# A change to a kernel

A Trainium2 kernel in Tile for eight cores. Each change is traced through the code before it is run; then its result is given, and at the end why.

## The inputs

From the reference program:

~~~python
kernel_name = 'mk_adaln_attn_ffn_d1_seqx_r8_5ad9c4'
~~~

The reference program's inputs, by name, type and shape, before any split over the cores:

~~~text
x: bfloat16 [128, 32, 256]
cond_2048: bfloat16 [128, 256]
L0_cond_rms_weight: bfloat16 [256]
L0_cond_Wk: bfloat16 [256, 256]
L0_cond_Wo: bfloat16 [256, 256]
L0_cond_ln_gamma: bfloat16 [256]
L0_cond_ln_beta: bfloat16 [256]
L0_attn_W_attn: bfloat16 [256, 768]
L0_attn_b_attn: bfloat16 [768]
L0_attn_W_proj: bfloat16 [256, 256]
L0_attn_b_proj: bfloat16 [256]
L0_cond2_W_ih: bfloat16 [256, 768]
L0_cond2_W_hh: bfloat16 [256, 768]
L0_cond2_b_ih: bfloat16 [768]
L0_cond2_b_hh: bfloat16 [768]
L0_ffn_weight: bfloat16 [256, 256]
L0_ffn_scale_weight: bfloat16 [256]
L0_ffn_bias: bfloat16 [256]
~~~

## The kernel

This version passes the check below. Parts that the changes do not touch are left out, as marked.

~~~python
import numpy as np
import ml_dtypes
from concourse import bass, mybir
BF = mybir.dt.bfloat16
F32 = mybir.dt.float32
AF = mybir.ActivationFunctionType
OP = mybir.AluOpType
AX = mybir.AxisListType
ROUNDS = [(0, 8), (8, 8), (16, 16)]
CHUNKS = [(0, 8), (8, 8), (16, 8), (24, 4), (28, 3), (31, 1)]
def input_shard_spec():
    return {"x": (("core_a", "core_b", "hbm"), None, None)}
# ... lines 13 to 20 left out
def _consts():
# ... lines 22 to 24 left out
    first = {"BS": (p // 4 == c32), "I128": (p == c128)}
    key, m = p % 32, 2.0 ** (-(8.0 / 32) * 1)
    val = np.where(key <= c32, (key - c32) * m, -30000.0).astype(np.float32)
    hi = val.astype(ml_dtypes.bfloat16).astype(np.float32)
# ... lines 29 to 31 left out
    second = {
# ... lines 33 to 35 left out
        "G4": (p // 32 == c128 // 32),
        "ONE32": (p // 32 == c32 // 8),
        "BB": np.where(p < 32, hi, np.where((p < 64) & (key <= c32), val - hi, 0.0)),
        "SEL": sel,
    }
    f = {
        "GM": (p // 8 == c128 // 8),
        "MS": (p % 8 == c[:, :8]),
        "MH": np.where((p // 8) % 4 == c[:, :4], 8.0 ** -0.5, 0.0),
        "MR": (p // 32 == c[:, :4]),
# ... lines 46 to 49 left out
def kernel(tc, ins, outs):
# ... lines 51 to 56 left out
    cf_d = nc.inline_tensor(a3, name="c_f32")
    ET = mybir.EngineType
    with (
        tc.sbuf_pool(name="w", bufs=1) as W,
        tc.sbuf_pool(name="st", bufs=2) as ST,
        tc.psum_pool(name="ps", bufs=1) as PS,
        tc.manual_schedule(engines={ET.PE, ET.Activation, ET.DVE, ET.Pool}),
    ):
        def bank(i, shape=(128, 512), dt=F32):
            return PS.tile(list(shape), dt, tag="b%d" % i, name="b%d" % i)
        def mm(o, l, r, start, stop=True, tp=None):
            nc.tensor.matmul(o, l, r, start=start, stop=stop, skip_group_check=True, tile_position=tp)
        xt = W.tile([128, 4, 256], BF, name="xt")
        c1 = W.tile([128, a1.shape[1]], BF, name="c1")
        c2 = W.tile([128, a2.shape[1]], BF, name="c2")
        cf = W.tile([128, a3.shape[1]], F32, name="cf")
        wk = W.tile([128, 2, 256], BF, name="wk")
        wo = W.tile([128, 2, 256], BF, name="wo")
        watt = W.tile([128, 2, 768], BF, name="watt")
        wproj = W.tile([128, 2, 256], BF, name="wproj")
        wih = W.tile([128, 2, 768], BF, name="wih")
        whh = W.tile([128, 2, 768], BF, name="whh")
        wff = W.tile([128, 2, 256], BF, name="wff")
        wrow = W.tile([2, 128], BF, name="wrow")
        qrow = W.tile([2, 128], BF, name="qrow")
        vrow = W.tile([14, 128], BF, name="vrow")
        brow = W.tile([128, 768], BF, name="brow")
        frow = W.tile([128, 256], BF, name="frow")
        h0r = W.tile([16, 256], BF, name="h0r")
        def wview(n):
            return ins[n].rearrange("(k p) n -> p k n", p=128)
        def rows(n):
            return ins[n].rearrange("(n p) -> n p", p=128)
        def row(n):
            return ins[n].rearrange("(o n) -> o n", o=1)
        zt = W.tile([128, 512], BF, name="zt")
        nc.vector.memset(zt[:], 0.0)
        nc.sync.dma_start(out=xt[:], in_=x.rearrange("(g b) t e -> (b t) g e", g=4))
        nc.scalar.dma_start(out=c1[:], in_=c1_d[:, :])
        nc.sync.dma_start(out=wk[:], in_=wview("L0_cond_Wk"))
        nc.gpsimd.dma_start(out=wrow[:], in_=rows("L0_cond_rms_weight"))
        nc.gpsimd.dma_start(out=qrow[:], in_=cond[1:2, :].rearrange("o (n p) -> (o n) p", p=128))
        nc.sync.dma_start(out=cf[:], in_=cf_d[:, :])
        nc.scalar.preload_act_table_set("natural_log_exp_and_others")
        nc.sync.dma_start(out=wo[:], in_=wview("L0_cond_Wo"))
        nc.sync.dma_start(out=c2[:], in_=c2_d[:, :])
        nc.sync.dma_start(out=watt[:], in_=wview("L0_attn_W_attn"))
        for i, (n, k) in enumerate((("L0_cond_ln_gamma", 2), ("L0_cond_ln_beta", 2), ("L0_attn_b_attn", 6),
                                    ("L0_attn_b_proj", 2), ("L0_ffn_scale_weight", 2))):
            o = (0, 2, 4, 10, 12)[i]
            nc.gpsimd.dma_start(out=vrow[o:o + k, :], in_=rows(n))
        nc.vector.memset(brow[:], 0.0)
        nc.vector.memset(frow[:], 0.0)
        RR = [W.tile([128, 64], F32, name="R%d" % i) for i in range(2)]
        for r in RR:
            nc.vector.memset(r[:], 0.0)
        nc.sync.dma_start(out=wproj[:], in_=wview("L0_attn_W_proj"))
        nc.sync.dma_start(out=wih[:], in_=wview("L0_cond2_W_ih"))
        nc.sync.dma_start(out=whh[:], in_=wview("L0_cond2_W_hh"))
        nc.gpsimd.dma_start(out=wff[:], in_=wview("L0_ffn_weight"))
        nc.sync.dma_start(out=brow[0:1, :], in_=row("L0_cond2_b_ih"))
        nc.sync.dma_start(out=brow[1:2, :], in_=row("L0_cond2_b_hh"))
        nc.sync.dma_start(out=frow[0:1, :], in_=row("L0_ffn_bias"))
        pid = nc.sync.partition_id()
        nc.sync.dma_start(out=h0r[:], in_=cond[bass.ds(pid * 16, 16), :])
        def C(k):
            src, (o, n) = (c1, o1[k]) if k in o1 else (c2, o2[k])
            return src[:, o:o + n]
        def Cf(k):
            o, n = o3[k]
            return cf[:, o:o + n]
        I128 = C("I128")
        wb = bank(3)
        def warm(n, cols=512):
            for _ in range(n):
                mm(wb[:, 0:cols], zt[:, 0:128], zt[:, 0:cols], start=True)
        whq = W.tile([128, 2, 768], BF, name="whq")
        whn = W.tile([128, 2, 768], BF, name="whn")
        wfs = W.tile([128, 2, 256], BF, name="wfs")
        for dst, gate, f in ((whq, 0, 0.25), (whq, 1, 0.5), (whq, 2, 0.125), (whn, 0, -0.5), (whn, 2, -0.25)):
# ... lines 137 to 162 stand in the diff
        for kk in range(2):
            mm(kp[:, 0:256], brT[:, kk, :], wkT[:, kk, :], start=(kk == 0))
# ... lines 165 to 171 stand in the diff
        vv = bank(5)
        for hk in range(2):
            for ok in range(2):
                mm(vv[:, hk:hk + 1], wk[:, ok, hk * 128:(hk + 1) * 128], wq[:, ok:ok + 1],
                   start=(hk == 0 and ok == 0))
        vvs = W.tile([128, 2], BF, name="vvs")
# ... lines 178 to 184 stand in the diff
        rr = W.tile([128, 1], F32, name="rr")
        nc.scalar.activation(lr[:], ssq[:], AF.Ln, scale=1.0 / 256, bias=Cf("EPS"))
        nc.scalar.activation(rr[:], lr[:], AF.Exp, scale=-0.5)
        sr = W.tile([128, 8], F32, name="sr")
# ... lines 189 to 196 stand in the diff
        for kk in range(2):
            mm(bwp[:, 0:256], brT[:, kk, :], woT[:, kk, :], start=(kk == 0))
        nm = W.tile([128, 1], F32, name="nm")
        nc.vector.tensor_reduce(nm[:], sp[:, 0:8], axis=AX.X, op=OP.max, negate=True)
        ee = W.tile([128, 8], F32, name="ee")
        den = W.tile([128, 1], F32, name="den")
        es = W.tile([128, 1], F32, name="es")
        nc.scalar.activation(ee[:], sp[:, 0:8], AF.Exp, bias=nm[:], accum_out=den[:])
        nc.scalar.activation(es[:], sc[:], AF.Exp, bias=nm[:])
        brWo = W.tile([128, 256], BF, name="brWo")
        nc.vector.tensor_copy(brWo[:], bwp[:, 0:256])
        xp = [bank(4 + g) for g in range(4)]
        for g in range(4):
            mm(xp[g][:, 0:256], I128, xt[:, g, :], start=True)
        rden = W.tile([128, 1], F32, name="rden")
        nc.vector.reciprocal(rden[:], den[:])
        brWoS = W.tile([128, 256], BF, name="brWoS")
        nc.vector.tensor_scalar(brWoS[:], brWo[:], es[:], rden[:], op0=OP.mult, op1=OP.mult)
        TM = C("TM")
        mv = W.tile([128, 4, 2], F32, name="mv")
        bs = W.tile([128, 4, 6], F32, name="bs")
        lv = W.tile([128, 4], F32, name="lv")
        rs = W.tile([128, 4], F32, name="rs")
        nmr = W.tile([128, 4], F32, name="nmr")
        xh = W.tile([128, 4, 256], BF, name="xh")
        for g in range(4):
            mm(xp[g][:, 0:256], TM[:, g * 128:(g + 1) * 128], brWoS[:], start=False)
        vp = bank(2, (128, 1024), BF)
        nc.tensor.transpose(vp[:, 0:14], vrow[:], I128[:14, :14])
        warm(4)
        def rstd(p):
            s = slice(2 * p, 2 * p + 2)
            nc.scalar.activation(lv[:, s], mv[:, s, 1], AF.Ln, bias=Cf("EPS"))
            nc.scalar.activation(rs[:, s], lv[:, s], AF.Exp, scale=-0.5)
        def nmr_dve(g):
            s = slice(g, g + 1)
            nc.vector.scalar_tensor_tensor(nmr[:, s], mv[:, g, 0:1], -1.0, rs[:, s], op0=OP.mult, op1=OP.mult)
        def xh_act(g):
            s = slice(g, g + 1)
            nc.scalar.activation(xh[:, g, :], xp[g][:, 0:256], AF.Identity, bias=nmr[:, s], scale=rs[:, s])
# ... lines 237 to 258 stand in the diff
        nc.vector.tensor_copy(vc[:], vp[:, 0:14])
        bag(1)
# ... lines 261 to 274 stand in the diff
        x1_half(0)
        xh_tr(2)
        xh_tr(3)
        x1_half(1)
# ... lines 279 to 286 stand in the diff
                mm(dst[hf][:, cs], watt[:, kk, off + hf * 128: off + 128 + hf * 128], x1T[:, kk, cs],
                   start=(kk == 0 and h == 0))
        qk_mm(pk, 256, 0, 0)
        qk_mm(pk, 256, 1, 0)
        qk_mm(pk, 256, 0, 1)
        qk_mm(pk, 256, 1, 1)
# ... lines 293 to 325 stand in the diff
                    for r in range(4):
# ... lines 327 to 338 stand in the diff
        P = [W.tile([128, 32, 4, nq], BF, name="P%d" % r) for r, (q0, nq) in enumerate(ROUNDS)]
        Pf = [p[:].rearrange("p f j q -> p (f j q)") for p in P]
        S, dgs, mxs = {}, {}, {}
        def s_bias(r, i, bk):
            q0, nq = ROUNDS[r]
            S[r, i] = bank(bk)
            mm(S[r, i][:].rearrange("p (f q) -> p f q", q=nq), I32R,
               C("BB")[:, q0:q0 + nq].unsqueeze(1).to_broadcast([128, 512 // nq, nq]), start=True)
        def s_mm(r, i):
            q0, nq = ROUNDS[r]
            n = 4 * nq
            for k in range(512 // n):
                f = i * (512 // n) + k
                mm(S[r, i][:, k * n:(k + 1) * n], kbd[:, f // 16, f % 16, :, :].rearrange("p h k -> p (h k)"),
                   qx[r][:, f, :, :].rearrange("p j q -> p (j q)"), start=False)
        def smax(r, i, part=None):
            if (r, i) not in mxs:
                mxs[r, i] = W.tile([128, 16], BF, name="mx%d%d" % (r, i))
            gs = slice(0, 16) if part is None else slice(part * 8, part * 8 + 8)
            nc.vector.tensor_reduce(mxs[r, i][:, gs], S[r, i][:].rearrange("p (b q) -> p b q", q=32)[:, gs, :],
                                    axis=AX.X, op=OP.max, apply_transpose=True, negate=True)
        def sdg(r, i, eng):
            dg = ST.tile([128, 32, 16], BF, name="dg", bufs=4)
            (nc.gpsimd if eng == "p" else nc.vector).tensor_tensor(
                dg[:], mxs[r, i][:].unsqueeze(1).to_broadcast([128, 32, 16]),
                I32X.rearrange("p (q b) -> p q b", b=16), op=OP.mult)
            dgs[r, i] = dg
        def g4(r, i):
            mm(S[r, i][:].rearrange("p (b q) -> p b q", q=32), C("G4"),
# ... lines 368 to 378 stand in the diff
        def su_mm(r, bk):
            q0, nq = ROUNDS[r]
            SU_[r] = bank(bk)
            for j in range(4):
                mm(SU_[r][32 * j:32 * j + 32, 0:32 * nq].rearrange("p (f q) -> p f q", q=nq), C("ONE32"),
                   P[r][:, :, j, :], start=True, tp=(0, 32 * j))
        def at_mm(r, hf, bk=None):
            q0, nq = ROUNDS[r]
            if bk is not None:
                AT[r] = bank(bk)
            for b in range(16):
                for j in range(4):
                    u = b * 8 + hf * 4 + j
                    f = hf * 16 + b
                    mm(AT[r][32 * j:32 * j + 32, f * nq:(f + 1) * nq], vbd[:, u, :, :].rearrange("p h d -> p (h d)"),
                       P[r][:, f, j, :], start=(b == 0 and hf == 0), tp=(0, 32 * j))
        def rinv_act(r):
            n = 32 * ROUNDS[r][1]
            ls = W.tile([128, n], F32, name="ls%d" % r)
# ... lines 398 to 431 stand in the diff
                nc.vector.tensor_scalar(dst, src, bp[:, ok:ok + 1], None, op0=OP.add)
        SEL = C("SEL")
        hs = W.tile([128, 2, 512], BF, name="hs")
        gbk = {}
        def ones(i, n):
            return SEL[:, i:i + 1].to_broadcast([128, n]).rearrange("p (s b) -> p s b", b=16)
        def gate_bias(gate, k, bk):
            gbk[gate, k] = bank(bk)
            v = gbk[gate, k][:].rearrange("p (s m b) -> p s m b", m=2, b=16)
            for m in range(2):
                mm(v[:, :, m, :], brow[:, gate * 256 + m * 128:gate * 256 + m * 128 + 128], ones(2, 256), start=(m == 0))
        def gate_x(gate, k, s0, ns, ms=(0, 1)):
            v = gbk[gate, k][:].rearrange("p (s m b) -> p s m b", m=2, b=16)
            t0 = (k * 16 + s0) * 16
            for m in ms:
                for kk in range(2):
                    mm(v[:, s0:s0 + ns, m, :], wih[:, kk, gate * 256 + m * 128:gate * 256 + m * 128 + 128],
                       xnT[:, kk, t0:t0 + ns * 16].rearrange("p (s b) -> p s b", b=16), start=False)
        def pair_view(k):
            return gbk[2, k][:].rearrange("p (s m b two) -> p s m b two", m=2, b=16, two=2)
        def pair_bias(k, bk):
            gbk[2, k] = bank(bk)
            for m in range(2):
                w = brow[:, 512 + m * 128:512 + m * 128 + 128]
                mm(pair_view(k)[:, :, m, :, 0], w, ones(1, 128), start=(m == 0))
                mm(pair_view(k)[:, :, m, :, 1], w, ones(3, 128), start=False)
        def pair_x(k):
            for m in range(2):
# ... lines 460 to 542 stand in the diff
                           sems=len(CHUNKS)) as cc:
            fill = {e: {t: [] for t in range(34)} for e in "pav"}
            def at(e, t, f, *a):
                fill[e][t].append(lambda: f(*a))
# ... lines 547 to 611 stand in the diff
                nc.sync.dma_start(out=out[:, t0:t0 + tn, :], in_=every[ci][:])
            for ci, (tb, te) in enumerate(((20, 21), (22, 23), (24, 25), (27, 28), (30, 31))):
                at("p", tb, ffn_begin, ci)
                at("p", te, ffn_mm, ci)
                at("a", te, ffn_out, ci, False)
            hprev, qcur, nu = h0[:], h0q, None
            for t in range(32):
                rb, zb, pb = gbk[0, t // 16], gbk[1, t // 16], gbk[2, t // 8]
                def rcol(bk):
                    return bk[:].rearrange("p (s m b) -> p s m b", m=2, b=16)[:, t % 16]
                pcol = pb[:].rearrange("p (s m b two) -> p s m b two", m=2, b=16, two=2)[:, t % 8]
                def wsl(g, m):
                    return slice(g * 256 + m * 128, g * 256 + m * 128 + 128)
                def rec(g, w, src, kk):
                    for m in range(2):
                        if g == 2:
                            mm(pcol[:, m], w[:, kk, wsl(2, m)],
                               src[:, kk, :].unsqueeze(2).to_broadcast([128, 16, 2]), start=False)
                        else:
                            mm(rcol(rb if g == 0 else zb)[:, m, :], w[:, kk, wsl(g, m)], src[:, kk, :], start=False)
                for g in (0, 2):
                    for kk in range(2):
                        rec(g, whq, qcur, kk)
                if nu is not None:
                    for kk in range(2):
                        rec(0, whn, nu, kk)
                    for kk in range(2):
                        rec(2, whn, nu, kk)
                for kk in range(2):
                    rec(1, whq, hprev, kk)
                R = RR[t % 2]
                nc.scalar.activation(R[:].rearrange("p (mb two) -> p mb two", two=2)[:, :, 1],
                                     rcol(rb).rearrange("p m b -> p (m b)"), AF.Tanh, scale=0.5)
                run("p", t)
                Z = ST.tile([128, 2, 16], F32, name="Z")
                nc.scalar.activation(Z[:], rcol(zb), AF.Tanh, scale=0.5)
                sca = ST.tile([128, 32], F32, name="sca")
# ... lines 649 to 655 stand in the diff
                    N.append(n)
                run("a", t)
                q = ST.tile([128, 2, 16], BF, name="q")
                nc.vector.scalar_tensor_tensor(q[:], Z[:], 1.0, hprev, op0=OP.add, op1=OP.mult)
                nuf = ST.tile([128, 2, 16], BF, name="nuf")
                for m in range(2):
                    nc.vector.scalar_tensor_tensor(nuf[:, m, :], Z[:, m, :], -1.0, N[m][:], op0=OP.add, op1=OP.mult)
                hnew = hs[:, :, t * 16:(t + 1) * 16]
                nc.vector.scalar_tensor_tensor(hnew, q[:], 0.5, nuf[:], op0=OP.mult, op1=OP.subtract)
                run("v", t)
                qcur, nu, hprev = q, nuf, hnew
            ci = len(CHUNKS) - 1
            ffn_begin(ci)
            ffn_mm(ci)
            ffn_out(ci, True)
~~~

## The check

Each version is built for the chip and then run in the instruction-level simulator with its race detector on. The run must end, and the outputs must be finite and agree with the reference within bounds. A version can fail by a data race, a semaphore race, a deadlock, NaN or inf, wrong values, a read of memory that it has not written, or a refusal by the build. The simulator fills memory that was never written with NaN and refuses most reads of bytes that still belong to an earlier tile. Tile gives a tile its slot at its first write; tiles of one tag take their slots in the order in which the code first writes them, while other ready work may be reordered; a deadlock over slots is found when the kernel is built.

## Change 1, to the kernel above

~~~diff
--- before.py
+++ after.py
@@ -137,26 +137,26 @@
             gs = slice(gate * 256, gate * 256 + 256)
             nc.gpsimd.tensor_scalar(dst[:, :, gs], whh[:, :, gs], f, 1.0, op0=OP.mult, op1=OP.mult)
         warm(5)
-        brp = bank(0)
+        brp = [bank(kk) for kk in range(2)]
         for kk in range(2):
             for g in range(4):
-                mm(brp[:, kk * 128 + g * 32: kk * 128 + g * 32 + 32],
-                   xt[:, g, kk * 128:(kk + 1) * 128], C("BS"), start=(kk == 0 and g == 0))
+                mm(brp[kk][:, g * 32: g * 32 + 32],
+                   xt[:, g, kk * 128:(kk + 1) * 128], C("BS"), start=(g == 0))
         brT = W.tile([128, 2, 128], BF, name="brT")
-        nc.vector.tensor_copy(brT[:, 0, :], brp[:, 0:128])
-        nc.scalar.copy(brT[:, 1, :], brp[:, 128:256])
+        nc.vector.tensor_copy(brT[:, 0, :], brp[0][:, 0:128])
+        nc.scalar.copy(brT[:, 1, :], brp[1][:, 0:128])
         wkT = W.tile([128, 2, 256], BF, name="wkT")
         woT = W.tile([128, 2, 256], BF, name="woT")
-        def transpose_w(src, tag):
-            tp = bank(tag, (128, 1024), BF)
+        def transpose_w(src, tags):
+            tps = [bank(tag, (128, 1024), BF) for tag in tags]
             for hk in range(2):
                 for ok in range(2):
-                    nc.tensor.transpose(tp[:, hk * 256 + ok * 128: hk * 256 + ok * 128 + 128],
+                    nc.tensor.transpose(tps[hk][:, ok * 128: ok * 128 + 128],
                                         src[:, ok, hk * 128:(hk + 1) * 128], I128)
-            return tp
-        tpw = transpose_w(wk, 7)
-        nc.vector.tensor_copy(wkT[:, 0, :], tpw[:, 0:256])
-        nc.scalar.copy(wkT[:, 1, :], tpw[:, 256:512])
+            return tps
+        tpw = transpose_w(wk, (7, 6))
+        nc.vector.tensor_copy(wkT[:, 0, :], tpw[0][:, 0:256])
+        nc.scalar.copy(wkT[:, 1, :], tpw[1][:, 0:256])
         wqr = W.tile([2, 128], BF, name="wqr")
         nc.vector.tensor_mul(wqr[:], wrow[:], qrow[:])
         kp = bank(1)
@@ -165,7 +165,7 @@
         sq = W.tile([128, 256], BF, name="sq")
         ssq = W.tile([128, 1], F32, name="ssq")
         nc.scalar.activation(sq[:], kp[:, 0:256], AF.Square, accum_out=ssq[:])
-        wqp = bank(6, (128, 1024), BF)
+        wqp = bank(5, (128, 1024), BF)
         nc.tensor.transpose(wqp[:, 0:2], wqr[:], I128[:2, :2])
         wq = W.tile([128, 2], BF, name="wq")
         nc.vector.tensor_copy(wq[:], wqp[:, 0:2])
@@ -178,7 +178,7 @@
         nc.vector.tensor_copy(vvs[:], vv[:, 0:2])
         for kk in range(2):
             mm(vv[:, 8:9], brT[:, kk, :], vvs[:, kk:kk + 1], start=False)
-        tpo = transpose_w(wo, 4)
+        tpo = transpose_w(wo, (4, 0))
         num = W.tile([128, 1], F32, name="num")
         nc.vector.tensor_copy(num[:], vv[:, 8:9])
         lr = W.tile([128, 1], F32, name="lr")
@@ -189,8 +189,8 @@
         nc.vector.tensor_scalar(sr[:], Cf("MS"), rr[:], num[:], op0=OP.mult, op1=OP.mult)
         sc = W.tile([128, 1], F32, name="sc")
         nc.vector.tensor_mul(sc[:], rr[:], num[:])
-        nc.scalar.copy(woT[:, 0, :], tpo[:, 0:256])
-        nc.vector.tensor_copy(woT[:, 1, :], tpo[:, 256:512])
+        nc.scalar.copy(woT[:, 0, :], tpo[0][:, 0:256])
+        nc.vector.tensor_copy(woT[:, 1, :], tpo[1][:, 0:256])
         sp = bank(1)
         mm(sp[:, 0:8], Cf("GM"), sr[:], start=True)
         bwp = bank(2)
@@ -237,22 +237,26 @@
         def xh_dve(g):
             s = slice(g, g + 1)
             nc.vector.tensor_scalar(xh[:, g, :], xp[g][:, 0:256], mv[:, g, 0:1], rs[:, s], op0=OP.subtract, op1=OP.mult)
-        tpk = [bank(h, (128, 1024), BF) for h in range(2)]
+        tpk = {}
         def xh_tr(g):
             h, o = g // 2, (g % 2) * 128
             for kk in range(2):
-                nc.tensor.transpose(tpk[h][:, kk * 256 + o:kk * 256 + o + 128], xh[:, g, kk * 128:(kk + 1) * 128], I128)
+                if (h, kk) not in tpk:
+                    tpk[h, kk] = bank(2 * h + kk, (128, 1024), BF)
+                nc.tensor.transpose(tpk[h, kk][:, o:o + 128], xh[:, g, kk * 128:(kk + 1) * 128], I128)
         x1T = W.tile([128, 2, 512], BF, name="x1T")
         vc = W.tile([128, 14], F32, name="vc")
         gam, bet = vc[:, 0:2], vc[:, 2:4]
         def x1_half(h):
             cs = slice(h * 256, h * 256 + 256)
-            nc.scalar.activation(x1T[:, 0, cs], tpk[h][:, 0:256], AF.Identity, bias=bet[:, 0:1], scale=gam[:, 0:1])
-            nc.vector.tensor_scalar(x1T[:, 1, cs], tpk[h][:, 256:512], gam[:, 1:2], bet[:, 1:2], op0=OP.mult, op1=OP.add)
+            nc.scalar.activation(x1T[:, 0, cs], tpk[h, 0][:, 0:256], AF.Identity, bias=bet[:, 0:1], scale=gam[:, 0:1])
+            nc.vector.tensor_scalar(x1T[:, 1, cs], tpk[h, 1][:, 0:256], gam[:, 1:2], bet[:, 1:2], op0=OP.mult, op1=OP.add)
         def bst(g):
             nc.vector.bn_stats(bs[:, g, :], xp[g][:, 0:256])
         def bag(g):
             nc.vector.bn_aggr(mv[:, g, :], bs[:, g, :])
+        bv = W.tile([128, 2], BF, name="bv")
+        bp = W.tile([128, 2], F32, name="bp")
         bst(0)
         bst(1)
         bag(0)
@@ -261,14 +265,21 @@
         rstd(0)
         bst(2)
         bst(3)
+        nc.vector.tensor_copy(bv[:], vc[:, 8:10])
         nmr_dve(0)
         bag(2)
         bag(3)
         xh_act(0)
         xh_dve(1)
+        misc = bank(2)
+        for ok in range(2):
+            for ik in range(2):
+                mm(misc[:, ok:ok + 1], wproj[:, ik, ok * 128:ok * 128 + 128], bv[:, ik:ik + 1],
+                   start=(ok == 0 and ik == 0))
         xh_tr(0)
         xh_tr(1)
         rstd(1)
+        nc.vector.tensor_add(bp[:], misc[:, 0:2], vc[:, 10:12])
         nmr_dve(3)
         xh_dve(2)
         xh_act(3)
@@ -279,8 +290,8 @@
         qT = W.tile([128, 2, 512], BF, name="qT")
         kT = W.tile([128, 2, 512], BF, name="kT")
         kbd = W.tile([128, 2, 16, 4, 32], BF, name="kbd")
-        pk = [bank(2 + hf) for hf in range(2)]
-        pq = [bank(4 + hf) for hf in range(2)]
+        pk = [bank(4 + hf) for hf in range(2)]
+        pq = [bank(6 + hf) for hf in range(2)]
         def qk_mm(dst, off, hf, h):
             cs = slice(h * 256, h * 256 + 256)
             for kk in range(2):
@@ -293,33 +304,44 @@
         for hf in range(2):
             for h in range(2):
                 qk_mm(pq, 0, hf, h)
+        h0 = W.tile([128, 2, 16], BF, name="h0")
+        h0q = W.tile([128, 2, 16], BF, name="h0q")
+        hp = bank(1, (128, 1024), BF)
+        for kk in range(2):
+            nc.tensor.transpose(hp[:, kk * 16:kk * 16 + 16], h0r[:, kk * 128:(kk + 1) * 128], I128[:16, :16])
         nc.scalar.activation(kT[:, 0, :], pk[0][:], AF.Identity, bias=vc[:, 6:7])
+        nc.scalar.activation(qT[:, 0, :], pq[0][:], AF.Identity, bias=vc[:, 4:5])
         nc.scalar.activation(kT[:, 1, :], pk[1][:], AF.Identity, bias=vc[:, 7:8])
-        nc.scalar.activation(qT[:, 0, :], pq[0][:], AF.Identity, bias=vc[:, 4:5])
         nc.scalar.activation(qT[:, 1, :], pq[1][:], AF.Identity, bias=vc[:, 5:6])
+        nc.vector.tensor_scalar(h0[:], hp[:, 0:32].rearrange("p (k b) -> p k b", k=2), 2.0, None, op0=OP.mult)
+        nc.vector.tensor_scalar(h0q[:], hp[:, 0:32].rearrange("p (k b) -> p k b", k=2), 4.0, None, op0=OP.mult)
         def kexp(hf, h, eng):
             src = kT[:, hf, :].rearrange("p (b k) -> p b k", k=32)
-            if eng == "s":
-                nc.scalar.activation(kbd[:, hf, :, h, :], src, AF.Copy, scale=Cf("MH")[:, h:h + 1])
+            if eng == "p":
+                nc.gpsimd.tensor_scalar(kbd[:, hf, :, h, :], src, Cf("MH")[:, h:h + 1], 1.0, op0=OP.mult, op1=OP.mult)
             else:
                 nc.vector.tensor_scalar(kbd[:, hf, :, h, :], src, Cf("MH")[:, h:h + 1], None, op0=OP.mult)
         qx = [W.tile([128, 32, 4, nq], BF, name="qx%d" % r) for r, (q0, nq) in enumerate(ROUNDS)]
-        def qexp(r, hfs=(0, 1)):
+        def qexp(r, hfs=(0, 1), eng="v"):
             q0, nq = ROUNDS[r]
             lo, hi = hfs[0] * 16, hfs[-1] * 16 + 16
             for j in range(4):
-                nc.vector.tensor_scalar(qx[r][:, lo:hi, j, :],
-                                        qT[:].rearrange("p f (b q) -> p (f b) q", q=32)[:, lo:hi, q0:q0 + nq],
-                                        Cf("MR")[:, j:j + 1], None, op0=OP.mult)
+                e = nc.gpsimd if eng == "p" else nc.vector
+                e.tensor_scalar(qx[r][:, lo:hi, j, :],
+                                qT[:].rearrange("p f (b q) -> p (f b) q", q=32)[:, lo:hi, q0:q0 + nq],
+                                Cf("MR")[:, j:j + 1], 1.0, op0=OP.mult, op1=OP.mult)
         for h in range(4):
             kexp(0, h, "v")
-        for h in range(3):
-            kexp(1, h, "v")
-        qexp(0)
+        qexp(0, (0,))
+        kexp(1, 2, "p")
+        kexp(1, 3, "p")
+        kexp(1, 0, "v")
+        kexp(1, 1, "v")
+        qexp(0, (1,))
         vcm = W.tile([128, 1024], BF, name="vcm")
         vbd = W.tile([128, 128, 4, 8], BF, name="vbd")
         def v_proj(g):
-            pv = bank(6 + g)
+            pv = bank(2 + g)
             for bb in range(8):
                 b = g * 8 + bb
                 for kk in range(2):
@@ -327,12 +349,16 @@
                         wv = watt[:, kk, 512:768].rearrange("p (j h d) -> p j h d", h=4, d=8)[:, :, r, :]
                         mm(pv[32 * r:32 * r + 32, bb * 64:bb * 64 + 64],
                            x1T[:, kk, b * 32:b * 32 + 32], wv, start=(bb == 0 and kk == 0), tp=(0, 32 * r))
+            return pv
+        def v_evac(g, pv):
             nc.scalar.copy(vcm[:, g * 512:(g + 1) * 512], pv[:])
         def vmask(g, r, eng):
             src = vcm[:, g * 512:(g + 1) * 512].rearrange("p (u d) -> p u d", d=8)
             dst = vbd[:, g * 64:(g + 1) * 64, r, :]
             if eng == "s":
                 nc.scalar.activation(dst, src, AF.Copy, scale=Cf("MR")[:, r:r + 1])
+            elif eng == "v":
+                nc.vector.tensor_scalar(dst, src, Cf("MR")[:, r:r + 1], None, op0=OP.mult)
             else:
                 nc.gpsimd.tensor_scalar(dst, src, Cf("MR")[:, r:r + 1], 1.0, op0=OP.mult, op1=OP.mult)
         I32R, I32X = C("I32R"), C("I32X")
@@ -368,11 +394,7 @@
                dgs[r, i][:].rearrange("p q b -> p b q"), start=False)
         def pexp(r, i):
             nc.scalar.activation(Pf[r][:, i * 512:(i + 1) * 512], S[r, i][:], AF.Exp)
-        bv = W.tile([128, 2], BF, name="bv")
-        bp = W.tile([128, 2], F32, name="bp")
         wfT = W.tile([128, 2, 256], BF, name="wfT")
-        h0 = W.tile([128, 2, 16], BF, name="h0")
-        h0q = W.tile([128, 2, 16], BF, name="h0q")
         attnT = [W.tile([128, 2, 16 * nq], BF, name="attnT%d" % r) for r, (q0, nq) in enumerate(ROUNDS)]
         xnT = W.tile([128, 2, 512], BF, name="xnT")
         AT, RI, SU_, PR = {}, {}, {}, {}
@@ -398,34 +420,54 @@
             RI[r] = W.tile([128, n], F32, name="ri%d" % r)
             nc.scalar.activation(ls[:], SU_[r][:, 0:n], AF.Ln)
             nc.scalar.activation(RI[r][:], ls[:], AF.Exp, scale=-1.0)
-        def rinv_dve(r, k):
-            if r not in RI:
-                RI[r] = W.tile([128, 32 * ROUNDS[r][1]], F32, name="ri%d" % r)
-            cs = slice(k * 64, k * 64 + 64)
-            nc.vector.reciprocal(RI[r][:, cs], SU_[r][:, cs])
+        RC, RP = {}, {}
+        def sums(r, bk):
+            nq = ROUNDS[r][1]
+            RP[r] = bank(bk)
+            for s in range(nq):
+                mm(RP[r][:, s * 4:s * 4 + 4], Pf[r][:, s * 128:(s + 1) * 128],
+                   C("G4").rearrange("p (h k) -> p h k", k=32)[:, :, 0], start=(s == 0))
+        def recip(r):
+            n = 4 * ROUNDS[r][1]
+            RC[r] = W.tile([128, n], BF, name="rc%d" % r)
+            with nc.allow_low_precision(reason="the reciprocal feeds a bf16 matmul"):
+                nc.vector.reciprocal(RC[r][:], RP[r][:, 0:n])
+        def spread(r, bk):
+            nq = ROUNDS[r][1]
+            RP[r] = bank(bk)
+            for s in range(nq):
+                for j in range(4):
+                    mm(RP[r][32 * j:32 * j + 32, s * 32:s * 32 + 32].rearrange("p (f q) -> p f q", q=nq),
+                       RC[r][:, s * 4:s * 4 + 4].unsqueeze(2).to_broadcast([128, 4, 8]),
+                       I128.rearrange("p (f j q) -> p f j q", j=4, q=nq)[:, :, j, :], start=(s == 0), tp=(0, 32 * j))
+        def spread_e(r):
+            n = 32 * ROUNDS[r][1]
+            RI[r] = W.tile([128, n], F32, name="ri%d" % r)
+            nc.scalar.copy(RI[r][:], RP[r][:, 0:n])
         def norm(r, hf=None):
             n = 16 * ROUNDS[r][1]
             fl = attnT[r][:].rearrange("p f n -> p (f n)")
             cs = slice(0, 2 * n) if hf is None else slice(hf * n, hf * n + n)
             nc.vector.tensor_tensor(fl[:, cs], AT[r][:, cs], RI[r][:, cs], op=OP.mult)
-        def proj_x(r, bk):
+        def proj_x(r, bks):
             q0, nq = ROUNDS[r]
-            PR[r] = bank(bk)
+            n = 16 * nq
+            tiles = [bank(bk) for bk in bks]
             for ok in range(2):
+                split = len(bks) == 2
+                PR[r, ok] = tiles[ok][:, 0:n] if split else tiles[0][:, ok * n:(ok + 1) * n]
                 for g in range(4):
-                    o = ok * 16 * nq + g * 4 * nq
-                    mm(PR[r][:, o:o + 4 * nq].rearrange("p (b t) -> p b t", t=nq),
+                    mm(PR[r, ok][:, g * 4 * nq:(g + 1) * 4 * nq].rearrange("p (b t) -> p b t", t=nq),
                        xt[:, g, ok * 128:(ok + 1) * 128],
-                       I128.rearrange("p (b t) -> p b t", t=32)[:, :, q0:q0 + nq], start=(g == 0 and ok == 0))
+                       I128.rearrange("p (b t) -> p b t", t=32)[:, :, q0:q0 + nq],
+                       start=(g == 0 and (ok == 0 or split)))
         def proj_w(r, ok):
-            nq = ROUNDS[r][1]
             for ik in range(2):
-                mm(PR[r][:, ok * 16 * nq:(ok + 1) * 16 * nq], wproj[:, ik, ok * 128:(ok + 1) * 128],
-                   attnT[r][:, ik, :], start=False)
+                mm(PR[r, ok], wproj[:, ik, ok * 128:(ok + 1) * 128], attnT[r][:, ik, :], start=False)
         def proj_e(r, ok, eng):
             q0, nq = ROUNDS[r]
             dst = xnT[:, ok, q0 * 16:(q0 + nq) * 16].rearrange("p (t b) -> p t b", b=16)
-            src = PR[r][:, ok * 16 * nq:(ok + 1) * 16 * nq].rearrange("p (b t) -> p t b", t=nq)
+            src = PR[r, ok].rearrange("p (b t) -> p t b", t=nq)
             if eng == "s":
                 nc.scalar.activation(dst, src, AF.Identity, bias=bp[:, ok:ok + 1])
             else:
@@ -460,83 +502,60 @@
                 for kk in range(2):
                     mm(pair_view(k)[:, :, m, :, 1], wih[:, kk, 512 + m * 128:512 + m * 128 + 128],
                        xnT[:, kk, k * 128:(k + 1) * 128].rearrange("p (s b) -> p s b", b=16), start=False)
-        v_proj(0)
-        kexp(1, 3, "s")
-        for r in range(4):
-            vmask(0, r, "p")
+        pv0 = v_proj(0)
+        pv1 = v_proj(1)
+        v_evac(0, pv0)
+        v_evac(1, pv1)
         s_bias(0, 0, 0)
         s_bias(0, 1, 1)
         s_mm(0, 0)
         s_mm(0, 1)
-        v_proj(1)
+        for r in range(4):
+            vmask(0, r, "p")
         vmask(1, 0, "p")
-        vmask(1, 1, "p")
+        vmask(1, 1, "s")
         vmask(1, 2, "s")
-        vmask(1, 3, "s")
         smax(0, 0)
+        vmask(1, 3, "v")
+        smax(0, 1)
         sdg(0, 0, "v")
-        smax(0, 1)
         sdg(0, 1, "v")
-        qexp(1)
-        s_bias(1, 0, 2)
+        s_bias(1, 0, 4)
+        s_bias(1, 1, 5)
         g4(0, 0)
         pexp(0, 0)
-        s_bias(1, 1, 3)
         g4(0, 1)
         pexp(0, 1)
+        qexp(1)
+        qexp(2, eng="p")
+        for ok in range(2):
+            nc.gpsimd.tensor_scalar(wfs[:, ok, :], wff[:, ok, :], vc[:, 12 + ok:13 + ok], 0.5, op0=OP.mult, op1=OP.mult)
         s_mm(1, 0)
         s_mm(1, 1)
-        smax(1, 0)
-        sdg(1, 0, "v")
         su_mm(0, 0)
         rinv_act(0)
+        nc.scalar.preload_act_table(AF.Tanh)
         at_mm(0, 0, bk=1)
         at_mm(0, 1)
+        smax(1, 0)
         smax(1, 1)
+        sdg(1, 0, "v")
+        proj_x(0, (6, 7))
+        gate_bias(0, 0, 2)
+        gate_bias(1, 0, 0)
+        norm(0)
         sdg(1, 1, "v")
         g4(1, 0)
-        pexp(1, 0)
-        g4(1, 1)
-        pexp(1, 1)
-        norm(0)
-        proj_x(0, 2)
         proj_w(0, 0)
         proj_w(0, 1)
-        nc.vector.tensor_copy(bv[:], vc[:, 8:10])
-        misc = bank(4)
-        for ok in range(2):
-            for ik in range(2):
-                mm(misc[:, ok:ok + 1], wproj[:, ik, ok * 128:ok * 128 + 128], bv[:, ik:ik + 1],
-                   start=(ok == 0 and ik == 0))
-        nc.vector.tensor_add(bp[:], misc[:, 0:2], vc[:, 10:12])
-        for ok in range(2):
-            nc.gpsimd.tensor_scalar(wfs[:, ok, :], wff[:, ok, :], vc[:, 12 + ok:13 + ok], 0.5, op0=OP.mult, op1=OP.mult)
-        hp = bank(5, (128, 1024), BF)
-        for kk in range(2):
-            nc.tensor.transpose(hp[:, kk * 16:kk * 16 + 16], h0r[:, kk * 128:(kk + 1) * 128], I128[:16, :16])
         proj_e(0, 0, "s")
         proj_e(0, 1, "v")
-        nc.vector.tensor_scalar(h0[:], hp[:, 0:32].rearrange("p (k b) -> p k b", k=2), 2.0, None, op0=OP.mult)
-        nc.vector.tensor_scalar(h0q[:], hp[:, 0:32].rearrange("p (k b) -> p k b", k=2), 4.0, None, op0=OP.mult)
-        gate_bias(0, 0, 3)
-        gate_bias(1, 0, 0)
         pair_bias(0, 1)
+        g4(1, 1)
         gate_x(0, 0, 0, 8)
         pair_x(0)
         gate_x(1, 0, 0, 8)
-        qexp(2)
-        for i in range(4):
-            s_bias(2, i, 4 + i)
-            s_mm(2, i)
-            smax(2, i)
-            sdg(2, i, "p")
-        for i in range(4):
-            g4(2, i)
-            pexp(2, i)
-        su_mm(1, 4)
-        rinv_act(1)
-        su_mm(2, 6)
-        nc.scalar.preload_act_table(AF.Tanh)
+        pexp(1, 0)
         every = [W.tile([128, tn, 256], BF, name="every%d" % i) for i, (t0, tn) in enumerate(CHUNKS)]
         fbk = {}
         with tc.collective(replica_groups=[list(range(8))], shared_outs=[e[:] for e in every],
@@ -547,65 +566,95 @@
             def run(e, t):
                 for f in fill[e][t]:
                     f()
-            def wf_tr():
-                fbk["w"] = transpose_w(wfs, 2)
-            at("p", 0, wf_tr)
-            at("a", 0, lambda: nc.scalar.copy(wfT[:], fbk["w"][:, 0:512].rearrange("p (k n) -> p k n", k=2)))
-            at("p", 0, lambda: at_mm(1, 0, bk=5))
-            at("p", 1, lambda: at_mm(1, 1))
-            at("v", 1, lambda: norm(1))
-            at("p", 1, lambda: proj_x(1, 2))
-            at("p", 2, lambda: (proj_w(1, 0), proj_w(1, 1)))
-            at("a", 2, lambda: proj_e(1, 0, "s"))
-            at("a", 2, lambda: proj_e(1, 1, "s"))
-            at("p", 3, lambda: gate_x(0, 0, 8, 8))
-            at("p", 4, lambda: gate_x(1, 0, 8, 8))
-            at("p", 3, lambda: pair_bias(1, 4))
-            at("p", 5, lambda: pair_x(1))
-            for k in range(8):
-                at("v", 2 + k, rinv_dve, 2, k)
-            at("p", 6, lambda: at_mm(2, 0, bk=7))
-            at("p", 7, lambda: at_mm(2, 1))
+            at("a", 0, lambda: pexp(1, 1))
+            at("p", 1, lambda: sums(1, 5))
+            at("v", 1, lambda: recip(1))
+            at("p", 1, lambda: at_mm(1, 0, bk=4))
+            at("p", 2, lambda: spread(1, 5))
+            at("a", 2, lambda: spread_e(1))
+            at("p", 2, lambda: at_mm(1, 1))
+            at("v", 3, lambda: norm(1))
+            at("p", 3, lambda: proj_x(1, (5,)))
+            at("p", 4, lambda: (proj_w(1, 0), proj_w(1, 1)))
+            at("a", 4, lambda: (proj_e(1, 0, "s"), proj_e(1, 1, "s")))
+            at("p", 4, lambda: pair_bias(1, 4))
+            at("p", 5, lambda: gate_x(0, 0, 8, 8))
+            at("p", 6, lambda: gate_x(1, 0, 8, 8))
+            at("p", 7, lambda: pair_x(1))
+            at("p", 0, lambda: (s_bias(2, 0, 3), s_mm(2, 0)))
+            at("v", 0, lambda: (smax(2, 0), sdg(2, 0, "p")))
+            at("p", 1, lambda: (s_bias(2, 1, 6), s_mm(2, 1)))
+            at("v", 2, lambda: (smax(2, 1), sdg(2, 1, "p")))
+            at("p", 2, lambda: g4(2, 0))
+            at("a", 2, lambda: pexp(2, 0))
+            at("p", 3, lambda: (s_bias(2, 2, 7), s_mm(2, 2)))
+            at("v", 4, lambda: (smax(2, 2), sdg(2, 2, "p")))
+            at("p", 4, lambda: g4(2, 1))
+            at("a", 5, lambda: pexp(2, 1))
+            at("p", 5, lambda: (s_bias(2, 3, 3), s_mm(2, 3)))
+            at("v", 5, lambda: (smax(2, 3), sdg(2, 3, "p")))
+            at("p", 6, lambda: g4(2, 2))
+            at("a", 6, lambda: pexp(2, 2))
+            at("p", 7, lambda: g4(2, 3))
+            at("a", 7, lambda: pexp(2, 3))
+            at("p", 8, lambda: sums(2, 6))
+            at("v", 8, lambda: recip(2))
+            at("p", 8, lambda: at_mm(2, 0, bk=7))
+            at("p", 9, lambda: spread(2, 6))
+            at("a", 9, lambda: spread_e(2))
+            at("p", 9, lambda: at_mm(2, 1))
             at("v", 10, lambda: norm(2, 0))
             at("v", 11, lambda: norm(2, 1))
-            at("p", 9, lambda: proj_x(2, 2))
-            at("p", 10, lambda: gate_bias(0, 1, 5))
-            at("p", 11, lambda: gate_bias(1, 1, 6))
-            at("p", 12, lambda: proj_w(2, 0))
-            at("p", 12, lambda: proj_w(2, 1))
+            at("p", 10, lambda: proj_x(2, (5,)))
+            at("p", 11, lambda: gate_bias(0, 1, 6))
+            at("p", 11, lambda: gate_bias(1, 1, 3))
+            at("p", 10, lambda: pair_bias(2, 1))
+            at("p", 12, lambda: (proj_w(2, 0), proj_w(2, 1)))
             at("a", 12, lambda: proj_e(2, 0, "s"))
             at("a", 13, lambda: proj_e(2, 1, "s"))
             at("p", 14, lambda: gate_x(0, 1, 0, 8))
             at("p", 15, lambda: gate_x(1, 1, 0, 8))
+            at("p", 15, lambda: pair_x(2))
             at("p", 16, lambda: gate_x(0, 1, 8, 8))
             at("p", 17, lambda: gate_x(1, 1, 8, 8))
-            at("p", 13, lambda: pair_bias(2, 1))
-            at("p", 15, lambda: pair_x(2))
             at("p", 18, lambda: pair_bias(3, 4))
             at("p", 19, lambda: pair_x(3))
+            def wf_tr():
+                fbk["w"] = transpose_w(wfs, (5, 7))
+            def wf_e(k):
+                nc.scalar.copy(wfT[:, k, :], fbk["w"][k][:, 0:256])
+            at("p", 18, wf_tr)
+            at("a", 18, wf_e, 0)
+            at("a", 18, wf_e, 1)
+            def halves(ci):
+                if ci == len(CHUNKS) - 1:
+                    return [(fbk[ci][k][:, 0:128], slice(k * 128, k * 128 + 128)) for k in range(2)]
+                return [(fbk[ci][0][:, 0:256], slice(0, 256))]
             def ffn_begin(ci):
                 t0, tn = CHUNKS[ci]
                 nt, ts = tn * 16, slice(t0 * 16, (t0 + tn) * 16)
-                fp = bank(7)
-                fbk[ci] = fp
-                mm(fp[:nt, 0:256], SEL[:, 0:1].to_broadcast([128, nt]), frow[:], start=True)
+                fbk[ci] = [bank(5), bank(7)] if ci == len(CHUNKS) - 1 else [bank((5, 7)[ci % 2])]
+                for fp, es in halves(ci):
+                    mm(fp[:nt], SEL[:, 0:1].to_broadcast([128, nt]), frow[:, es], start=True)
                 for kk in range(2):
-                    mm(fp[:nt, kk * 128:(kk + 1) * 128], xnT[:, kk, ts], I128, start=False)
+                    fp = fbk[ci][kk][:nt, 0:128] if len(fbk[ci]) == 2 else fbk[ci][0][:nt, kk * 128:kk * 128 + 128]
+                    mm(fp, xnT[:, kk, ts], I128, start=False)
             def ffn_mm(ci):
                 t0, tn = CHUNKS[ci]
                 nt, ts = tn * 16, slice(t0 * 16, (t0 + tn) * 16)
-                for kk in range(2):
-                    mm(fbk[ci][:nt, 0:256], hs[:, kk, ts], wfT[:, kk, :], start=False)
+                for fp, es in halves(ci):
+                    for kk in range(2):
+                        mm(fp[:nt], hs[:, kk, ts], wfT[:, kk, es], start=False)
             def ffn_out(ci, last):
                 t0, tn = CHUNKS[ci]
                 nt = tn * 16
                 fp = fbk[ci]
                 mine = W.tile([nt, 256], BF, name="mine%d" % ci)
                 if last:
-                    nc.vector.tensor_copy(mine[:, 0:128], fp[:nt, 0:128])
-                    nc.scalar.copy(mine[:, 128:256], fp[:nt, 128:256])
+                    nc.vector.tensor_copy(mine[:, 0:128], fp[0][:nt, 0:128])
+                    nc.scalar.copy(mine[:, 128:256], fp[1][:nt, 0:128])
                 else:
-                    nc.scalar.copy(mine[:], fp[:nt, 0:256])
+                    nc.scalar.copy(mine[:], fp[0][:nt, 0:256])
                 inc = cc.remote_dma_broadcast_einops(every[ci][:], mine[:], remote_sem=cc.sems[ci],
                                                      repeat="R (t b) e -> S (R b) t e", sizes={"b": 16})
                 cc.wait_inc(cc.sems[ci], inc, acquire=[every[ci][:]])
@@ -649,7 +698,7 @@
                 N = []
                 for m in range(2):
                     pin = pcol[:, m].rearrange("p b two -> p (b two)")
-                    so = sca[:] if m == 0 else pin
+                    so = sca[:] if m == 0 else rcol(rb).rearrange("p m b -> p (m b)")
                     nc.vector.tensor_tensor_scan(so, R[:, m * 32:m * 32 + 32], pin, 0.0, op0=OP.mult, op1=OP.add)
                     n = ST.tile([128, 16], F32, name="N%d" % m)
                     nc.scalar.activation(n[:], so.rearrange("p (b two) -> p b two", two=2)[:, :, 1], AF.Tanh)
~~~

### Trace

1. Diff in order.
- `brp` becomes two tiles (banks 0, 1). `transpose_w` takes two tags: `wk` (7, 6), `wo` (4, 0). `wqp` moves to 5.
- `tpk` becomes lazy, banks `2*h+kk`. `misc`, `bv`, `bp` move up, with `misc` in bank 2.
- `pk` moves to 4, 5 and `pq` to 6, 7. `hp` moves up, bank 1.
- `kexp` and `qexp` gain a Pool form. `v_proj` uses 2, 3 with evacuation split off; `vmask` gains a DVE form.
- `sums`, `recip`, `spread`, `spread_e` replace `su_mm`/`rinv` for rounds 1 and 2. `proj_x` takes one or two banks.
- Round 1's `pexp(1,1)` and normaliser and round 2's `s_bias` to `pexp` move into the `fill` slots. The FFN alternates banks 5 and 7; the last chunk takes both.
- The m=1 scan writes to `rcol(rb)`.

2. Scheduling rule. PE, ACT, DVE and Pool keep program order, and each `b%d` tag has one slot. A cycle needs a bank's next first write to be emitted before the old tile's last reader, or to need something behind itself on a queue. Each bank is walked for that.

3. Prologue.
- Bank 0: `brp[0]` (DVE copy), `tpo[1]` (copy to `woT[:, 1, :]`), `tpk[0,0]`.
- Bank 1: `brp[1]` (ACT copy), `kp` (Square), `sp` (`nm`, `ee`), `tpk[0,1]`, `hp`.
- Bank 5: `wqp` is read into `wq` before `vv`; `vv` is read into `num` before `xp[1]`.
- Banks 4, 6, 7: `tpo[0]`, `tpw[1]`, `tpw[0]` are all copied before `mm(xp[g]...start=True)`.
- Bank 3: `wb` ends with `warm(4)`, then `tpk[1,1]`.
Every reader is emitted first.

4. Does bank 2 tangle, holding `bwp`, `vp`, `misc`, `tpk[1,0]`? `vc` copies `vp` before `bv` reads `vc`, and `misc` follows. `nc.vector.tensor_add(bp[:], misc[:, 0:2], ...)` precedes `xh_dve(2)` on DVE, and `xh_tr(2)` needs `xh[2]`, so the bank is free in time. In `misc`, only ok=0, ik=0 clears; column 1's first matmul finds clear bits and overwrites, as the Trainium skill describes for PSUM accumulation.

5. `brp[kk]` starts at g=0 in each bank, since the banks are separate. In `transpose_w`, hk selects the tile and ok the column half, so `tpw[0][:, 0:256]` holds the old columns 0 to 255. `tpk[h, kk]` holds g%2 at columns 0 or 128, which `x1_half` reads as 0:256. The values are unchanged.

6. Coverage of the masks. `kexp` hf=0 runs h=0..3 on DVE; hf=1 runs h=2, 3 on Pool and 0, 1 on DVE: all eight. `qexp(0)` covers 0:16 then 16:32; `qexp(1)` and `qexp(2)` cover all. `vmask(0, 0..3)` is on Pool; `vmask(1, ...)` is Pool, ACT, ACT, DVE. All sources are SBUF, so Pool meets no PSUM.

7. Before the loop.
- `pv0`, `pv1` (2, 3) follow the `x1_half(1)` reads.
- `S[0,0]` and `S[0,1]` (0, 1) follow `tpk[0,0]` and the `h0q` read of `hp`.
- `S[1,*]` (4, 5) follow the `kT` reads of `pk`.
- `SU_[0]` (0) follows `pexp(0,0)`; `AT[0]` (1) follows `pexp(0,1)`.
- `PR` (6, 7) follows the `qT` reads.
- Gates (2, 0) follow `v_evac(0)` and the Ln in `rinv_act(0)`; pair 0 (1) follows `norm(0)`.
On DVE, `sdg(1,0)`, `norm(0)`, `sdg(1,1)` wait only on work emitted earlier (for `norm(0)` also ACT's `rinv_act(0)`), while PE reaches `g4(1,1)` after `proj_w`. There is no cycle. `dg` has four slots: `(2,0)` reuses `(0,0)`, released by `g4(0,0)`.

8. Does the new normaliser keep its indexing? For r=1, nq=8, `Pf` has 1024 columns, 8 slices of 128, each four f values. `sums` gives row m=(f',j,q), column s*4+h; G4 columns 0, 32, 64, 96 pick heads 0 to 3. Last trip s=7 writes 28:32, and `recip` reads 0:32, so every word is written. `spread` puts 1/sum at partition 32j+8h+d, column s*32+f'*8+q = f*8+q, matching `SU_` and `AT`. For r=2, nq=16: 16 slices of two f values, s=15 ends at column 512, `recip` reads 0:64. The index sums agree.

9. `spread` has start at s=0 for each j, that is once per quadrant; later s find clear bits and overwrite. `sums` clears once over all quadrants. The stationary operand is `[128, 4, 8]` with a zero last step. `ffn_begin` uses a broadcast stationary operand too, though of two dimensions; the Trainium skill describes operands as step/count pairs but does not say whether the builder takes this 3-D form. This stays a residual risk. The bf16 reciprocal is under `allow_low_precision`, and its error is about that of the bf16 `P`.

10. Loop banks, by slot.
- Bank 3: `S[2,0]` p0, last read a2; `S[2,3]` p5, last read a7; gate (1,1) p11.
- Bank 4: `S[1,0]`, `AT[1]` p1, read v3; pair 1 p4, used to t=15; pair 3 p18.
- Bank 5: `pexp(1,1)` a0; sums p1, recip v1; spread p2, read a2; `PR[1]` p3, read a4; `PR[2]` p10, read a13; `wf` p18, read a18; chunk 0 p20.
- Bank 6: `S[2,1]` p1, read a5; sums p8, recip v8; spread p9, read a9; gate (0,1) p11.
- Bank 7: `S[2,2]` p3, read a6; `AT[2]` p8, read v11; `wf` p18; chunk 1 p22.
- Bank 1: pair 0 ends at t=7; pair 2 p10.
Each read slot precedes the next write slot; in one step p is emitted before a, and a before v.

11. Data order. t=8 needs `xnT` 128:256: `proj_e(1)` a4, `gate_x` p5 and p6, `pair_x(1)` p7. t=16 needs `proj_e(2)` a13, `gate_x` p14 and p15, `pair_x(2)` p15. t=24 is fed by p16, p17, p19. `sdg(2,i)` at v0, v2, v4, v5 precede `g4` at p2, p4, p6, p7. `RI[2]` a9 precedes `norm` v10.

12. FFN. Chunk 2 (t 16 to 23) multiplies at p25; chunk 4 (28 to 30) at p31, after `hs` of t=30. Bank 5: chunk 0 read a21, chunk 2 begins p24, read a25, chunk 4 begins p30, read a31, then the last chunk. The last has nt=16 and halves 0:128 and 128:256, one bank each, both started.

13. Does the scan into `rcol(rb)` destroy a live value? Column t%16 is 32 contiguous fp32 words, read only by the R tanh, and the scan needs R. Later steps use other columns. VectorE writes leave the written bits alone, and fp32 output is legal. One input is PSUM, the other SBUF. A concurrent `gate_x` in that bank is serialised by Tile's bank tracking.

14. `preload_act_table(AF.Tanh)` now precedes `pexp(1,0)`. The Trainium skill's activation page lists tanh with exp in `exp_and_others` and says the back end places a load before any activation that needs one, so Exp stays correct.

15. Weighing: no fault follows from the printed lines. The riskiest new access is the rapid turnover of bank 5 at t=0 to 4, closed by `at("a", 2, lambda: spread_e(1))` ahead of `proj_x(1, (5,))` at p3. The remaining doubt is the builder's view of the 3-D stationary operand and left-out lines. The forecast is a pass.

Verdict before the run: it passes the check (chance of passing: 80 in 100).

### Result

The version was refused by the build.

~~~text
AssertionError: matmul: the stationary operand (lhsT) lowers to [[32, 128], [1, 4], [0, 8]], which must be a [K, M] pattern with exactly one free dimension (got 3 dims including the partition dim); slice or rearrange lhsT so its free dims merge (the compiler back end: "RHS AP can only have one free dimension")
~~~

## Trying a fix

Step 9 left this open: `spread`'s `unsqueeze(2).to_broadcast([128, 4, 8])` is the refused `[[32, 128], [1, 4], [0, 8]]`, 32 being `RC[1]`'s row width; steps 1 and 0 cannot merge. The repair needs stored copies. `sums` can produce them, since `G4` repeats each head's column.

~~~diff
--- before.py
+++ after.py
@@ -426,8 +426,8 @@
             RP[r] = bank(bk)
             for s in range(nq):
-                mm(RP[r][:, s * 4:s * 4 + 4], Pf[r][:, s * 128:(s + 1) * 128],
-                   C("G4").rearrange("p (h k) -> p h k", k=32)[:, :, 0], start=(s == 0))
+                mm(RP[r][:, s * 32:s * 32 + 32].rearrange("p (h d) -> p h d", d=8), Pf[r][:, s * 128:(s + 1) * 128],
+                   C("G4").rearrange("p (h k) -> p h k", k=32)[:, :, 0:8], start=(s == 0))
         def recip(r):
-            n = 4 * ROUNDS[r][1]
+            n = 32 * ROUNDS[r][1]
             RC[r] = W.tile([128, n], BF, name="rc%d" % r)
             with nc.allow_low_precision(reason="the reciprocal feeds a bf16 matmul"):
@@ -439,5 +439,5 @@
                 for j in range(4):
                     mm(RP[r][32 * j:32 * j + 32, s * 32:s * 32 + 32].rearrange("p (f q) -> p f q", q=nq),
-                       RC[r][:, s * 4:s * 4 + 4].unsqueeze(2).to_broadcast([128, 4, 8]),
+                       RC[r][:, s * 32:s * 32 + 32],
                        I128.rearrange("p (f j q) -> p f j q", j=4, q=nq)[:, :, j, :], start=(s == 0), tp=(0, 32 * j))
         def spread_e(r):
~~~

The stationary slice is now 32 contiguous columns, h*8+d, one free dimension. `sums` writes 8*32 = 256 columns in round 1 and 16*32 = 512 in round 2, exactly one bank, and `recip` reads just those. `RC` grows to 512 and 1024 bytes per partition, a small SBUF risk. Bank order is unchanged. What weighs more is a fault the early refusal hid, such as the bf16 reciprocal's error or a race in the loop. Chance of passing: 77 in 100.

The patched version passed the check.

The run confirms that the build takes the flat slice and that the outputs stay within bounds; the patched version was not run on a chip. The patch cures the fault and keeps the change's new normaliser, its bf16 reciprocal included. What it gives up is compactness: `sums` and `recip` handle eight times the columns, and `RC` takes more SBUF.

## Why change 1 failed

The deciding rule comes from the build's message: a stationary operand is a [K, M] pattern with exactly one free dimension. A broadcast is no fault in itself, since `SEL[:, 0:1].to_broadcast([128, nt])` in `ffn_begin` has one free dimension. Before the change, `su_mm` did this work with `C("ONE32")` as its stationary operand, a plain column slice, and kept the several dimensions on the moving side and the output.

On a chip. The build refuses this version, so no program exists and nothing reaches a chip.

The trace in hindsight. Step 9 went wrong. It found the exact operand, "The stationary operand is `[128, 4, 8]` with a zero last step", noted that the broadcast in `ffn_begin` has two dimensions only, and then left the point as "a residual risk". Step 15 forecast a pass over it, and its "no fault follows from the printed lines" is false: the printed `spread` and the printed width of `RC` give the refused pattern, and this operand, not the turnover of bank 5, was what failed.

The forecast bet that lhsT may keep two free dimensions that do not merge. The printed code hinted otherwise: `kbd[:, f // 16, f % 16, :, :].rearrange("p h k -> p (h k)")` and `vbd[:, u, :, :].rearrange("p h d -> p (h d)")` flatten the stationary side to one dimension, while moving operands such as `P[r][:, :, j, :]` keep several.

Step 8's index sums hold for the values, and the patched version leaves the layout that `spread` writes as step 8 gives it. Its column `s*4+h` becomes eight equal columns from `s*32+h*8`.

To carry over. When a change gives a matmul without `perf_mode=DoubleRow` a new stationary operand, write out its [step, count] pairs and merge them: more than one free dimension left, as with a zero-step broadcast behind a unit step, is refused by the build even where the moving operand has several.
